# Moving the transposed-row copy out of PSUM from the Vector engine to the Scalar engine in the projection phase, with new ordering for the index turns

A Trainium2 kernel in raw Bass, reviewed for correctness before it was run.

## The reference

~~~python
import numpy as np
import jax
import jax.numpy as jnp
def _softmax(x, axis=-1):
    return jax.nn.softmax(x, axis=axis)
def _gelu(x):
    return jax.nn.gelu(x, approximate=True)
def _silu(x):
    return jax.nn.silu(x)
def _sigmoid(x):
    return jax.nn.sigmoid(x)
def _layernorm(x, axis=-1, eps=1e-05):
    m = jnp.mean(x, axis=axis, keepdims=True)
    v = jnp.var(x, axis=axis, keepdims=True)
    return (x - m) / jnp.sqrt(v + eps)
def _scatter_add(tgt, idx, src, axis=0):
    return tgt.at[idx].add(src)
def _segment_sum(src, seg, n):
    return jax.ops.segment_sum(src, seg, n)
kernel_name = 'mk_gnn_preln_d2_gnn_r8_7b115a'
def setup_inputs(seed: int=0):
    np.random.seed(seed)
    _w = jnp.asarray
    def _rec_inputs():
        import jax
        import jax.numpy as jnp
        _gk = jax.random.key(seed)
        x = -0.0003713 + 1 * jax.random.normal(jax.random.fold_in(_gk, 1), (12500, 128), jnp.float32)
        _s = jax.random.randint(jax.random.fold_in(_gk, 2), (100000,), 0, 12500, jnp.int32)
        _d = jax.random.randint(jax.random.fold_in(_gk, 3), (100000,), 0, 12500, jnp.int32)
        _loop = jnp.arange(12500, dtype=jnp.int32)
        src = jnp.concatenate([_s, _d, _loop])
        dst = jnp.concatenate([_d, _s, _loop])
        _o = jnp.argsort(dst, stable=True)
        src = src[_o]
        dst = dst[_o]
        edge_type_8 = jax.random.randint(jax.random.fold_in(_gk, 13), (212500,), 0, 8, jnp.int32)
        return (x, src, dst, edge_type_8)
    x, src, dst, edge_type_8 = _rec_inputs()
    def _L0_gnn_setup():
        import jax, jax.numpy as jnp
        import numpy as np
        N, E, D, R, H = (12500, 75000, 128, 8, 512)
        def _layernorm(x, g, b, eps=1e-05):
            mu = jnp.mean(x, axis=-1, keepdims=True)
            var = jnp.mean((x - mu) ** 2, axis=-1, keepdims=True)
            return (x - mu) / jnp.sqrt(var + eps) * g + b
        key = jax.random.key(seed)
        ks = jax.random.split(key, 9)
        s = 0.02
        return {'x': jax.random.normal(ks[0], (N, D), dtype=jnp.float32), 'src': jax.random.randint(ks[1], (E,), 0, N, dtype=jnp.int32), 'dst': jax.random.randint(ks[2], (E,), 0, N, dtype=jnp.int32), 'edge_type': jax.random.randint(ks[3], (E,), 0, R, dtype=jnp.int32), 'W_rel': jax.random.normal(ks[4], (R, D, D), dtype=jnp.float32) * s, 'W_self': jax.random.normal(ks[5], (D, D), dtype=jnp.float32) * s, 'b_conv': jnp.zeros((D,), dtype=jnp.float32), 'ln1_g': jnp.ones((D,), dtype=jnp.float32), 'ln1_b': jnp.zeros((D,), dtype=jnp.float32), 'ln2_g': jnp.ones((D,), dtype=jnp.float32), 'ln2_b': jnp.zeros((D,), dtype=jnp.float32), 'W1': jax.random.normal(ks[6], (D, H), dtype=jnp.float32) * s, 'b1': jnp.zeros((H,), dtype=jnp.float32), 'W2': jax.random.normal(ks[7], (H, D), dtype=jnp.float32) * s, 'b2': jnp.zeros((D,), dtype=jnp.float32)}
    _L0_gnn_all = _L0_gnn_setup()
    _L0_gnn_in = {k: v for k, v in _L0_gnn_all.items() if k in ('W_rel', 'W_self', 'b_conv', 'ln1_g', 'ln1_b', 'ln2_g', 'ln2_b', 'W1', 'b1', 'W2', 'b2')}
    del _L0_gnn_all
    def _L1_gnn_setup():
        import jax, jax.numpy as jnp
        import numpy as np
        N = 6250
        E = 75000
        IN = 128
        H = 4
        C = 32
        B = 3
        NEG_SLOPE = 0.2
        key = jax.random.key(seed)
        ks = jax.random.split(key, 6)
        x = jax.random.normal(ks[0], (N, IN), dtype=jnp.float32)
        edge_index = jax.random.randint(ks[1], (2, E), 0, N)
        coeffs_t = jnp.array([0.25, 0.5, 0.25], dtype=jnp.float32)
        glorot_w = float(np.sqrt(2.0) * np.sqrt(6.0 / (H * C + IN)))
        glorot_a = float(np.sqrt(2.0) * np.sqrt(6.0 / (1 + C)))
        lin_weight = jax.random.uniform(ks[2], (B, H * C, IN), jnp.float32, -glorot_w, glorot_w)
        lin_bias = jnp.zeros((B, H * C), dtype=jnp.float32)
        att_src = jax.random.uniform(ks[3], (B, 1, H, C), jnp.float32, -glorot_a, glorot_a)
        att_dst = jax.random.uniform(ks[4], (B, 1, H, C), jnp.float32, -glorot_a, glorot_a)
        return {'x': x, 'edge_index': edge_index, 'coeffs_t': coeffs_t, 'lin_weight': lin_weight, 'lin_bias': lin_bias, 'att_src': att_src, 'att_dst': att_dst}
    _L1_gnn_all = _L1_gnn_setup()
    _L1_gnn_in = {k: v for k, v in _L1_gnn_all.items() if k in ('coeffs_t', 'lin_weight', 'lin_bias', 'att_src', 'att_dst')}
    del _L1_gnn_all
    return {'x': x, 'src': src, 'dst': dst, 'edge_type_8': edge_type_8, 'L0_gnn_W_rel': _L0_gnn_in['W_rel'], 'L0_gnn_W_self': _L0_gnn_in['W_self'], 'L0_gnn_b_conv': _L0_gnn_in['b_conv'], 'L0_gnn_ln1_g': _L0_gnn_in['ln1_g'], 'L0_gnn_ln1_b': _L0_gnn_in['ln1_b'], 'L0_gnn_ln2_g': _L0_gnn_in['ln2_g'], 'L0_gnn_ln2_b': _L0_gnn_in['ln2_b'], 'L0_gnn_W1': _L0_gnn_in['W1'], 'L0_gnn_b1': _L0_gnn_in['b1'], 'L0_gnn_W2': _L0_gnn_in['W2'], 'L0_gnn_b2': _L0_gnn_in['b2'], 'L1_gnn_coeffs_t': _L1_gnn_in['coeffs_t'], 'L1_gnn_lin_weight': _L1_gnn_in['lin_weight'], 'L1_gnn_lin_bias': _L1_gnn_in['lin_bias'], 'L1_gnn_att_src': _L1_gnn_in['att_src'], 'L1_gnn_att_dst': _L1_gnn_in['att_dst']}
def reference(x, src, dst, edge_type_8, L0_gnn_W_rel, L0_gnn_W_self, L0_gnn_b_conv, L0_gnn_ln1_g, L0_gnn_ln1_b, L0_gnn_ln2_g, L0_gnn_ln2_b, L0_gnn_W1, L0_gnn_b1, L0_gnn_W2, L0_gnn_b2, L1_gnn_coeffs_t, L1_gnn_lin_weight, L1_gnn_lin_bias, L1_gnn_att_src, L1_gnn_att_dst):
    import jax
    import jax.numpy as jnp
    def _L0_gnn_ref(x, src, dst, edge_type, W_rel, W_self, b_conv, ln1_g, ln1_b, ln2_g, ln2_b, W1, b1, W2, b2):
        import jax, jax.numpy as jnp
        import numpy as np
        N, E, D, R, H = (12500, 75000, 128, 8, 512)
        def _layernorm(x, g, b, eps=1e-05):
            mu = jnp.mean(x, axis=-1, keepdims=True)
            var = jnp.mean((x - mu) ** 2, axis=-1, keepdims=True)
            return (x - mu) / jnp.sqrt(var + eps) * g + b
        n = x.shape[0]
        xW = jnp.einsum('nd,rde->nre', x, W_rel)
        msg = xW[src, edge_type]
        agg = jax.ops.segment_sum(msg, dst, num_segments=n)
        h = agg + x @ W_self + b_conv
        h = jax.nn.gelu(_layernorm(h, ln1_g, ln1_b), approximate=False)
        x = x + h
        ff = _layernorm(x, ln2_g, ln2_b)
        ff = jax.nn.gelu(ff @ W1 + b1, approximate=False) @ W2 + b2
        return x + ff
    def _L1_gnn_ref(x, edge_index, coeffs_t, lin_weight, lin_bias, att_src, att_dst):
        import jax, jax.numpy as jnp
        import numpy as np
        N = 6250
        E = 75000
        IN = 128
        H = 4
        C = 32
        B = 3
        NEG_SLOPE = 0.2
        W = jnp.einsum('b,boi->oi', coeffs_t, lin_weight)
        bias = jnp.einsum('b,bo->o', coeffs_t, lin_bias)
        a_src = jnp.einsum('b,bqhc->qhc', coeffs_t, att_src)
        a_dst = jnp.einsum('b,bqhc->qhc', coeffs_t, att_dst)
        n = x.shape[0]
        xt = (x @ W.T + bias).reshape(n, H, C)
        alpha_src = jnp.sum(xt * a_src, axis=-1)
        alpha_dst = jnp.sum(xt * a_dst, axis=-1)
        row, col = (edge_index[0], edge_index[1])
        alpha = alpha_src[row] + alpha_dst[col]
        alpha = jax.nn.leaky_relu(alpha, NEG_SLOPE)
        amax = jax.ops.segment_max(alpha, col, num_segments=n)
        ex = jnp.exp(alpha - amax[col])
        denom = jax.ops.segment_sum(ex, col, num_segments=n)
        alpha = ex / (denom[col] + 1e-16)
        msg = xt[row] * alpha[..., None]
        out = jax.ops.segment_sum(msg, col, num_segments=n)
        return out.reshape(n, H * C)
    edge_index = jnp.stack([src, dst])
    h = jnp.maximum(_layernorm(x, axis=-1), 0.0)
    x = x + _L0_gnn_ref(h, src, dst, edge_type_8, L0_gnn_W_rel, L0_gnn_W_self, L0_gnn_b_conv, L0_gnn_ln1_g, L0_gnn_ln1_b, L0_gnn_ln2_g, L0_gnn_ln2_b, L0_gnn_W1, L0_gnn_b1, L0_gnn_W2, L0_gnn_b2)
    h = jnp.maximum(_layernorm(x, axis=-1), 0.0)
    x = x + _L1_gnn_ref(h, edge_index, L1_gnn_coeffs_t, L1_gnn_lin_weight, L1_gnn_lin_bias, L1_gnn_att_src, L1_gnn_att_dst)
    return x
_drawn_inputs = setup_inputs
def setup_inputs(seed=0):
    import zlib
    import numpy as np
    out = dict(_drawn_inputs(seed))
    spreads = {'L0_gnn_b_conv': (0.0, 0.1),
     'L0_gnn_ln1_g': (1.0, 0.2),
     'L0_gnn_ln1_b': (0.0, 0.1),
     'L0_gnn_ln2_g': (1.0, 0.6),
     'L0_gnn_ln2_b': (0.0, 0.8),
     'L0_gnn_b1': (0.0, 0.569),
     'L0_gnn_b2': (0.0, 0.1),
     'L1_gnn_lin_bias': (0.0, 0.1)}
    factors = {'L1_gnn_att_dst': 11.777}
    for name, (base, spread) in spreads.items():
        noise = np.random.default_rng([zlib.crc32(name.encode()), seed]).standard_normal(out[name].shape)
        drawn = base * np.exp(spread * noise) if base else spread * noise
        out[name] = jnp.asarray(drawn.astype(out[name].dtype))
    for name, factor in factors.items():
        out[name] = (out[name] * factor).astype(out[name].dtype)
    return out
~~~

## The kernel before

This version passed the check below.

Parts that the change does not touch are left out, as marked.

~~~python
import concourse.bass as bass
import numpy as np
from concourse import mybir
from contextlib import ExitStack
P = 128
N, E, D, R, H = 12500, 212500, 128, 8, 512
HEADS, HC = 4, 32
BLOCKS = -(-N // P)
TAIL_ROWS = N - (BLOCKS - 1) * P
CHUNKS = 16
GROUP = CHUNKS * P
GROUPS = -(-E // GROUP)
BATCH = 7
BATCHES = BLOCKS // BATCH
SPARE = BATCH
WIDE = 14
ROUNDS = BLOCKS // WIDE
TURNS = 2
FIRST_TURN = 2
EARLY = 6
STORES = 4
STORE_W = STORES * R * D
XT = D + HEADS
HD = HC + 1
RUNS = 4
MAIN = GROUPS - 1
SLOTS = 4
QUAD = 4
SHIFT = 2
AGAIN = 0
PARTS = 4
QUADS = -(-(BLOCKS + SHIFT) // QUAD)
LAG = 2
AHEAD = GROUPS // SLOTS - LAG
BIG = float(2.0 ** 100)
SLICES = (0, 2, 7, 12)
ACT_FROM = SLICES[-1]
EPS = 1e-5
MAGIC = float(0x5F3759DF)
NEWTON = 3
LAST = E - (GROUPS - 1) * GROUP
EVEN = (GROUPS - 1) // 16 * 16
assert AHEAD - 1 == (MAIN - 3) // SLOTS - LAG and (BLOCKS + SHIFT) % QUAD == 0 and BLOCKS % WIDE == 0 and FIRST_TURN + -(-CHUNKS // TURNS) <= WIDE and EARLY < WIDE - 4 and BLOCKS % BATCH == 0 and GROUPS % SLOTS == 0 and BLOCKS % 2 == 0 and (MAIN - 3) % SLOTS == 0
f32, bf16 = mybir.dt.float32, mybir.dt.bfloat16
i16, i32, u32 = mybir.dt.int16, mybir.dt.int32, mybir.dt.uint32
ALU = mybir.AluOpType
ACT = mybir.ActivationFunctionType
AX = mybir.AxisListType
def first_of(n):
    return max(n * QUAD - SHIFT, 0) if isinstance(n, int) else n * QUAD - SHIFT
def seat(g):
    return g % SLOTS if g < SLOTS else (g + 1) % SLOTS
def use_of(g):
    return 1 if g < SLOTS else (g - SLOTS + 1 - (seat(g) or SLOTS)) // SLOTS + 2
class Chain:
    def __init__(self, eng, sem, base=0):
# ... lines 57 to 88 left out
RSQRT_STEPS = 4 + 3 * NEWTON
# ... lines 90 to 99 left out
STATS_STEPS = 2 + RSQRT_STEPS + 1
def stats_steps(nc, chain, stop, rows, stats, mv, var, tmp, rstd, shift):
    v = nc.vector
    n = len(rows)
    stop(chain.eng)
    for j, row in enumerate(rows[:-1]):
# ... lines 106 to 113 left out
def build(nc, x, src, dst, typ, W_rel, W_self, b_conv, g1, b1n, g2, b2n, W1, b1, W2, b2,
          coeffs, lin_w, lin_b, att_src, att_dst, out):
    dram = lambda name, shape, dt=f32: nc.dram_tensor(name, shape, dt).ap()
# ... lines 117 to 120 left out
    with ctx:
        sb = lambda name, shape, dt=f32: ctx.enter_context(nc.sbuf_tensor(name, shape, dt))
        pb = lambda name, shape, dt=f32: ctx.enter_context(nc.psum_tensor(name, shape, dt))
        sem = lambda name: ctx.enter_context(nc.semaphore(name))
# ... lines 125 to 170 left out
        A, Y, X = (sb(name, [P, QUAD, D]) for name in ("A", "Y", "X"))
# ... lines 172 to 176 left out
        G = sb("G", [P, SLOTS, CHUNKS, XT])
        onehot = sb("onehot", [P, CHUNKS, P])
        M = sb("M", [P, CHUNKS, HEADS, HD])
# ... lines 180 to 182 left out
        Z = sb("Z", [P, 5, HEADS])
# ... lines 184 to 207 left out
        linw = s_flat[:, 0:3 * D].rearrange("p (k d) -> p k d", k=3)
        wcomb = s_flat[:, 3 * D:4 * D]
        a8 = s_flat[:, 4 * D:5 * D + 2 * HEADS]
        small = s_flat[:, 5 * D + 2 * HEADS:5 * D + 2 * HEADS + 12]
        linb, atts, acomb, bcomb = small[:, 0:3], small[:, 3:9].rearrange("p (k b) -> p k b", k=2), small[:, 9:11], small[:, 11:12]
        turn = s_flat[:, 5 * D + 24:5 * D + 24 + GROUPS].bitcast(i32)
        xw = g_flat[:, 0:STORE_W].rearrange("p (s n) -> p s n", s=STORES)
        hs = g_flat[:, STORE_W:STORE_W + 2 * D].rearrange("p (s n) -> p s n", s=2)
        hT = g_flat[:, STORE_W + 2 * D:STORE_W + 4 * D].rearrange("p (s n) -> p s n", s=2)
        hid = w_all[:, 0:2 * H].rearrange("p (s n) -> p s n", s=2)
        xt_sbuf = w_all[:, 0:QUAD * XT].rearrange("p (j k) -> p j k", k=XT)
        tT = Y[:, :, :].rearrange("p j d -> p (j d)")
        w_self = w_all[:, R * D:]
        self_row = w_all[:, 0:H].rearrange("p (j d) -> p j d", j=QUAD)
        self_col = w_all[:, H:2 * H]
        agg_flat = agg[:, :, :].rearrange("p b d -> p (b d)")
        S = agg_flat[:, 0:(BLOCKS + 1) * XT].rearrange("p (b k) -> p b k", k=XT)
        w_flat = w_all[:, 0:2 * RUNS * P]
        miss = w_flat[:, 0:RUNS * P].bitcast(bf16).rearrange("p (s j d) -> p s j d", s=2, j=RUNS)
        hit = w_flat[:, RUNS * P:2 * RUNS * P].rearrange("p (j d) -> p j d", j=RUNS)
        prod = w1[:, :].rearrange("p (c q j) -> p c q j", c=CHUNKS, j=RUNS)
        w2_flat = w2[:, :, :].rearrange("p c d -> p (c d)")
        cand = w2_flat[:, 0:256].rearrange("p (j h c) -> p j h c", j=RUNS, h=HEADS)
        in_run = w2_flat[:, 256:384].rearrange("p (s j c) -> p s j c", s=2, j=RUNS)
        off_run = w2_flat[:, 384:512].rearrange("p (s j c) -> p s j c", s=2, j=RUNS)
        keyed = cand[:, :, 0, :]
        compact = m_flat[0:GROUPS, 0:GROUPS]
        e_flat = edge[:, :, :].rearrange("p c q -> p (c q)")
        first4, late, touch, order4 = (e_flat[0:GROUPS, k * QUADS:(k + 1) * QUADS] for k in (0, 1, 2, 4))
        compact4 = e_flat[0:QUADS, 3 * QUADS:4 * QUADS]
        ones = iota1[:, 0:1]
        quad = pb("quad", [P, 2048])
        banks = [quad[:, k * 512:k * 512 + 512] for k in range(4)] + [pb(f"bank{i}", [P, 512])[:, :] for i in range(4, 8)]
        pick_key = banks[5][:, RUNS * 2 * HEADS:RUNS * 2 * HEADS + 2 * CHUNKS].rearrange("p (k c) -> p k c", k=2)
        row_ps = banks[7][:, 0:3 * D].rearrange("p (k d) -> p k d", k=3)
        node_key = banks[7][:, 3 * D:3 * D + 2 * CHUNKS].rearrange("p (k c) -> p k c", k=2)
        rest_key = banks[7][:, 3 * D + 2 * CHUNKS:3 * D + 3 * CHUNKS]
        picks = [onehot[:, :, :], m_flat[:, 0:CHUNKS * P].rearrange("p (a b) -> p a b", b=P)]
        s_const, s_pool, s_load, s_edges, s_weights, s_rows, s_ident = (sem(n) for n in (
            "s_const", "s_pool", "s_load", "s_edges", "s_weights", "s_rows", "s_ident"))
        s_x = [sem(f"s_x{k}") for k in range(ROUNDS)]
        s_early, early_norm = sem("s_early"), sem("early_norm")
        dst_ps = sem("dst_ps")
        edges_ready, idx_set = sem("edges_ready"), sem("idx_set")
        s_edges_set, s_setpe, s_setdve, s_plan = (sem(n) for n in ("s_edges_set", "s_setpe", "s_setdve", "s_plan"))
        c_dve, c_plan = sem("c_dve"), sem("c_plan")
        h_norm, h_ready, hT_ps, hT_sb, xw_ps, xwB_ps, xwA_sb, xwB_sb = (sem(n) for n in (
            "h_norm", "h_ready", "hT_ps", "hT_sb", "xw_ps", "xwB_ps", "xwA_sb", "xwB_sb"))
        s_store = [sem(f"s_store{k}") for k in range(STORES)]
        tables_ready = [sem("tables_ready0"), sem("tables_ready1")]
        idx_ready = [sem("idx_ready0"), sem("idx_ready1")]
        gathered = [[sem(f"gathered{k}_{i}") for i in range(SLOTS)] for k in range(2)]
        last_gathered = [sem(f"last_gathered{k}") for k in range(PARTS)]
        oh_ready, agg_done, c_group = (sem(n) for n in ("oh_ready", "agg_done", "c_group"))
        again_free, again_idx, again_gathered = sem("again_free"), sem("again_idx"), sem("again_gathered")
        again_oh, again_done, c_again = sem("again_oh"), sem("again_done"), sem("c_again")
        c_dense = sem("c_dense")
        agg_set, self_rows, self_t, self_sb, self_ps, self_done = (sem(n) for n in (
            "agg_set", "self_rows", "self_t", "self_sb", "self_ps", "self_done"))
        s_xt, s_mid, s_back, mid_ready, dense_over = (sem(n) for n in ("s_xt", "s_mid", "s_back", "mid_ready", "dense_over"))
        (input_done, y_read, norm2_done, norm3_done, affine_done, gelu_done, t_ps, t_sb, up_ps, up_sb,
         down_ps, xt_ps, xt_sb) = (sem(n) for n in (
             "input_done", "y_read", "norm2_done", "norm3_done", "affine_done", "gelu_done", "t_ps", "t_sb",
             "up_ps", "up_sb", "down_ps", "xt_ps", "xt_sb"))
        idx_turned, state_set, c_att, c_list, c_prep = (sem(n) for n in ("idx_turned", "state_set", "c_att", "c_list", "c_prep"))
        groups, listed = Attention(sem, "group"), Attention(sem, "listed")
        rest_free, rest_idx, rest_gathered = sem("rest_free"), sem("rest_idx"), sem("rest_gathered")
        fin_done, s_out, c_fin = sem("fin_done"), sem("s_out"), sem("c_fin")
        DST_BANKS = (3, 6, 4, 5)
        def turns_of(b):
            n = (b - FIRST_TURN) * TURNS
            return [k for k in range(n, n + TURNS) if 0 <= k < CHUNKS]
        dve_stop, pe_stop, sp_stop, pool_stop, act_stop = (Stops(sem(f"{n}_stop")) for n in ("dve", "pe", "sp", "pool", "act"))
        def load_block(eng, g):
            return eng.value_load(plan[0:1, bass.ds(g, 1), 0:1], min_val=0, max_val=BLOCKS - 1)
        def load_count(eng):
            return eng.value_load(count[0:1, 0:1], min_val=1, max_val=GROUPS)
        def load_rest(eng, i):
            ways = eng.value_load(rest[0:1, 2, bass.ds(i, 1)], min_val=1, max_val=BLOCKS * RUNS)
            passes = eng.value_load(rest[0:1, 3, bass.ds(i, 1)], min_val=0, max_val=GROUPS * BLOCKS * RUNS)
            return ways, passes
        def rest_block(i):
            return rest[0:1, 1, bass.ds(i, 1)]
        def load_redo(eng, i):
            return eng.value_load(redo[0:1, bass.ds(i, 1)], min_val=0, max_val=BLOCKS - QUAD)
        def load_late(eng, i):
            return eng.value_load(redo[0:1, bass.ds(i, 1)], min_val=0, max_val=first_of(AHEAD) - QUAD)
        def load_redo_count(eng):
            return eng.value_load(redo_count[0:1, 0:1], min_val=1, max_val=QUADS)
        def load_rest_group(eng, i):
            return eng.value_load(rest[0:1, 0, bass.ds(i, 1)], min_val=0, max_val=GROUPS - 1)
        def load_rows(eng, lo, hi, done):
            eng.dma_start(x_res[:, lo:hi, :], x[lo * P:hi * P, :].rearrange("(b p) d -> p b d", p=P)).then_inc(done, 16)
# ... lines 301 to 305 left out
        def _(sp):
# ... lines 307 to 329 left out
            for k in range(STORES):
                sp.wait_ge(s_store[k], 16 * len(range(k, BLOCKS, STORES)) + 16)
            sp.sem_inc(tables_ready[0], 1)
            def store_quad(n, lo):
# ... lines 334 to 371 left out
        def _(pool):
# ... lines 373 to 450 left out
            def att_gather(gr, s, first=False):
                pool.wait_ge(idx_ready[1], gr + 1)
                if not first:
                    pool.wait_ge(groups.msg_ready, (gr - SLOTS) * 3 + 3)
                    pool.wait_ge(groups.tail_ready, gr - SLOTS + 1)
# ... lines 456 to 467 left out
        def _(act):
            a = nc.scalar
            load_rows(act, EARLY // 2, EARLY, s_early)
            load_rows(act, EARLY, WIDE - 4, s_x[0])
            load_rows(act, WIDE - 4, WIDE, s_x[0])
            for q in (2, 3):
                load_x(act, q)
            def load_ahead(i, j):
                q = (i + 2) * (WIDE // BATCH) + j // BATCH
                if j % BATCH == 2 and q < BATCHES:
                    if q == BATCHES - 1:
                        act.wait_ge(s_const, 1)
                    load_x(act, q)
                if j == WIDE - 1 and i + 3 == ROUNDS:
                    act.dma_start(x_res[0:TAIL_ROWS, BLOCKS - 1, :], x[(BLOCKS - 1) * P:N, :]).then_inc(s_x[ROUNDS - 1], 16)
            def load_weights(i, j):
                if (i, j) == (1, 0):
                    act.dma_start(w1[:, :], W1).then_inc(s_load, 16)
                if (i, j) == (1, 4):
                    act.dma_start(w2[:, :, :], W2.rearrange("(c p) d -> p c d", p=P)).then_inc(s_load, 16)
                if (i, j) == (1, 6):
                    act.wait_ge(s_const, 2)
                    act.dma_start(linw[:, :, :], lin_w.rearrange("b o i -> o b i")).then_inc(s_load, 16)
                for k, v in enumerate((g1, b1n, b2)):
                    if (i, j) == (2, 4 * k):
                        act.dma_start(rows[:, k + 1, :], v.rearrange("(o d) -> o d", o=1).to_broadcast([P, D])).then_inc(s_load, 16)
                if (i, j) == (3, 0):
                    act.dma_start(coef[:, :], coeffs.rearrange("(o d) -> o d", o=1).to_broadcast([P, 3])).then_inc(s_load, 16)
                with nc.allow_non_contiguous_dma("small columns"):
                    if (i, j) == (3, 4):
                        act.dma_start(cols[:, 0:1], g2.rearrange("(p o) -> p o", o=1)).then_inc(s_load, 16)
                    if (i, j) == (3, 6):
                        act.dma_start(cols[:, 1:2], b2n.rearrange("(p o) -> p o", o=1)).then_inc(s_load, 16)
                    if (i, j) == (4, 0):
                        act.dma_start(b1col[:, :], b1.rearrange("(c p) -> p c", p=P)).then_inc(s_load, 16)
                    if (i, j) == (4, 4):
                        act.dma_start(linb[:, :], lin_b.rearrange("b o -> o b")).then_inc(s_load, 16)
                    if (i, j) == (4, 6):
                        act.dma_start(atts[:, 0, :], att_src.rearrange("b q h c -> (q h c) b")).then_inc(s_load, 16)
                    if (i, j) == (4, 12):
                        act.dma_start(atts[:, 1, :], att_dst.rearrange("b q h c -> (q h c) b")).then_inc(s_load, 16)
            act.sem_inc(xwB_sb, 2)
            def norm(b, s):
                a.activation(hs[:, s, :], x_res[:, bass.ds(b, 1), :].rearrange("p a d -> p (a d)"), ACT.Relu,
                             bias=shift_all[:, bass.ds(b, 1)], scale=rstd_all[:, bass.ds(b, 1)]).then_inc(h_ready, 1)
            def evict_high(b, j):
                s = j % 2
                act.wait_ge(hT_ps, b + 1)
                norm(b + 2, s)
                act.wait_ge(xwB_ps, b + 1)
                act.wait_ge(s_store[b % STORES], b // STORES * 16 + 16)
                a.copy(xw[:, b % STORES, 512:R * D], banks[2 + 3 * s][:, :]).then_inc(xwB_sb, 1)
            act.wait_ge(s_rows, 16)
            act.wait_ge(early_norm, 1)
            act.wait_ge(s_const, 4)
            for s in range(2):
                norm(s, s)
            for i in range(ROUNDS):
                for j in range(WIDE):
                    if (i, j) == (0, EARLY - 2):
                        act.wait_ge(h_norm, 1)
                    if j == WIDE - 2 and i + 1 < ROUNDS:
                        act.wait_ge(h_norm, i + 2)
                    evict_high(i * WIDE + j, j)
                    load_ahead(i, j)
                    load_weights(i, j)
                    if j == BATCH:
                        a.activation(agg[:, i * WIDE:(i + 1) * WIDE, :], rows[:, 0:1, :].to_broadcast([P, WIDE, D]), ACT.Copy).then_inc(agg_set, 1)
            def first_indices(k, slots):
                for s in slots:
                    a.copy(idx[:, s, :], idx_all[:, s, :]).then_inc(idx_ready[k], 1)
            def next_indices(k, gr, s, done):
                act.wait_ge(gathered[k][s], done)
                a.copy(idx[:, s, :], idx_all[:, bass.ds(gr + SLOTS, 1), :].rearrange("p a c -> p (a c)")).then_inc(idx_ready[k], 1)
            act.wait_ge(idx_set, 1)
            act.wait_ge(s_const, 5)
            first_indices(0, range(SLOTS))
            def again_index(i, free):
                group = load_rest_group(act, i)
                act.wait_ge(again_free, free)
                act_stop(act)
                a.copy(idx[:, AGAIN, :], idx_all[:, bass.ds(group, 1), :].rearrange("p a c -> p (a c)")).then_inc(again_idx, 1)
            def load_indices(gr):
                act.wait_ge(gathered[0][seat(gr)], 16 * CHUNKS * (use_of(gr) - 1))
                a.copy(idx[:, seat(gr), :], idx_all[:, gr, :]).then_inc(idx_ready[0], 1)
            act.wait_ge(s_plan, 2)
            n = load_count(act)
            act.wait_ge(gathered[0][AGAIN], 16 * CHUNKS)
            again_index(0, 1)
            for gr in range(SLOTS, 2 * SLOTS - 1):
                load_indices(gr)
            with act.Fori(0, n) as i:
                again_index(i + 1, i + 2)
            act.wait_ge(again_idx, n + 1)
            act_stop(act)
            for gr in range(2 * SLOTS - 1, (LAG + 1) * SLOTS):
                load_indices(gr)
            def row_of(tile, lo, j):
                return tile[:, bass.ds(lo + j, 1), :].rearrange("p a d -> p (a d)")
            def input_norm(n, lo):
                if not isinstance(n, int) or n:
                    act.wait_ge(xt_ps, n)
                act_stop(act)
                for j in range(QUAD):
                    a.activation(Y[:, j, :], row_of(x_res, lo, j), ACT.Relu,
# ... lines 573 to 576 left out
            def turned(n, k, func):
                act.wait_ge(t_ps, n * 2 + k + 1)
                act_stop(act)
                a.activation(tT, banks[0][:, :], func).then_inc(t_sb, 1)
            def forward(n):
                act.wait_ge(y_read, n + 1)
                turned(n, 0, ACT.Copy)
                if not isinstance(n, int) or n:
                    act.wait_ge(s_xt, n * 16)
                for c in range(H // P):
                    act.wait_ge(up_ps, n * (H // P) + c + 1)
                    a.activation(hid[:, c % 2, :], banks[1 + c % 2][:, :], ACT.Gelu, bias=b1col[:, c:c + 1]).then_inc(up_sb, 1)
            def self_scalar(m, count):
# ... lines 590 to 592 left out
                act.wait_ge(self_t, m + 1)
                a.copy(self_col[:, 0:count * P], banks[0][:, 0:count * P]).then_inc(self_sb, 1)
            def quad_scalar(n, lo, last, own):
                if not last:
                    load_indices(n * SLOTS + (LAG + 1) * SLOTS)
                if own:
                    if not isinstance(n, int) or n:
                        act.wait_ge(s_xt, n * 16)
                    self_scalar(n, QUAD)
                    if last:
                        self_scalar(n + 1, BLOCKS - AHEAD * QUAD)
                input_norm(n, lo)
                if not last:
                    load_indices(n * SLOTS + (LAG + 1) * SLOTS + 1)
                first_gelu(n)
                if not last:
                    load_indices(n * SLOTS + (LAG + 1) * SLOTS + 2)
                forward(n)
                if not last and n < AHEAD - 2:
                    load_indices(n * SLOTS + (LAG + 1) * SLOTS + 3)
                turned(n, 1, ACT.Relu)
# ... lines 614 to 623 left out
            def att_scalar(kind, n, k, s):
# ... lines 625 to 629 left out
                act.wait_ge(kind.z_ready, n + 1)
                if kind is groups and (not isinstance(n, int) or n):
                    act.wait_ge(kind.sum_ps, n)
                act_stop(act)
                a.activation(banks[7][:, 0:CHUNKS * HEADS], z[:, :, :].rearrange("p c h -> p (c h)"), ACT.Exp).then_inc(kind.w_ready, 1)
                a.activation(M[:, :, :, HC:HD].rearrange("p c h o -> p c (h o)"), z[:, :, :], ACT.Exp).then_inc(kind.wcol_ready, 1)
                act.wait_ge(kind.wcol_ready, n + 1)
                act_stop(act)
                for c in range(ACT_FROM, CHUNKS):
                    for hd in range(HEADS):
                        ins = a.activation(M[:, c, hd, 0:HC], G[:, s, c, hd * HC:(hd + 1) * HC], ACT.Copy, scale=M[:, c, hd, HC:HD])
                ins.then_inc(kind.tail_ready, 1)
            def listed_index(i, free):
                group = load_rest_group(act, i)
                act.wait_ge(rest_free, free)
                act_stop(act)
                a.copy(idx[:, MAIN % SLOTS, :], idx_all[:, bass.ds(group, 1), :].rearrange("p a c -> p (a c)")).then_inc(rest_idx, 1)
            n = load_count(act)
            listed_index(0, 1)
# ... lines 649 to 656 left out
            act.wait_ge(rest_idx, n + 1)
            act_stop(act)
            first_indices(1, range(MAIN % SLOTS, SLOTS))
            att_scalar(groups, 0, 0, 0)
# ... lines 661 to 669 left out
        def _(dve):
# ... lines 671 to 697 left out
            WIDE_STEPS = 3 + 4 + 4 * NEWTON + 2
            FIRST_STEPS = 1 + 2 * (2 + 4 + 4 * NEWTON + 2)
# ... lines 700 to 708 left out
            norm_columns(c, 0, early_norm, 0, EARLY)
            dve.wait_ge(s_x[0], 32)
            dve_stop(dve)
            first_stats(c, EARLY, WIDE)
            def rest_stats(c, j):
                if j < 0:
                    first_means(c, EARLY, WIDE)
                    rsqrt_head(c, EARLY, WIDE)
                else:
                    rsqrt_newton(c, EARLY, WIDE)
                if j == NEWTON - 1:
                    norm_columns(c, 0, h_norm, EARLY, WIDE)
                    assert c.n == FIRST_STEPS, (c.n, FIRST_STEPS)
            def more_stats(i, j):
                base = i * WIDE_STEPS + FIRST_STEPS
                if j < 4:
                    lo, hi = (0, 4, 8, 12, WIDE)[j:j + 2]
                    if j == 0:
                        dve.wait_ge(s_x[i + 1], 16 * (WIDE // BATCH + (1 if i + 2 == ROUNDS else 0)))
                        dve_stop(dve)
                    for k in range(lo, hi - 1):
                        block_stats(i + 1, k)
                    ins = v.bn_stats(stats[:, hi - 1, :], x_res[:, bass.ds((i + 1) * WIDE + hi - 1, 1), :].rearrange("p a d -> p (a d)"))
                    if j == 3:
                        Chain(dve, c_dve, base).beside(ins)
                if j == 4:
                    dve.wait_ge(c_dve, base + 1)
                    dve_stop(dve)
                if j in (4, 5):
                    for k in range((j - 4) * (WIDE // 2), (j - 3) * (WIDE // 2)):
                        ins = v.bn_aggr(mv[:, k, :], stats[:, k, :])
                    Chain(dve, c_dve, base).beside(ins)
                if j == 6:
                    dve.wait_ge(c_dve, base + 3)
                    dve_stop(dve)
                    rsqrt_head(Chain(dve, c_dve, base + 3))
                if j in (7, 8, 9):
                    rsqrt_newton(Chain(dve, c_dve, base + 7 + 4 * (j - 7)))
                if j == 10:
                    norm_columns(Chain(dve, c_dve, base + 7 + 4 * NEWTON), i + 1, h_norm)
            dve.sem_inc(xwA_sb, 2)
            def turned(b, s, turns):
                dve.wait_ge(hT_ps, b + 1)
                dve_stop(dve)
                for n, k in enumerate(turns):
                    piece = banks[7 * s][:, P + n * GROUPS:P + (n + 1) * GROUPS]
                    ins = v.tensor_copy(idx_all[:, 0:GROUPS, :].rearrange("p g c -> p c g")[:, k, :], piece)
                    if k == CHUNKS - 1:
                        ins.then_inc(idx_set, 1)
                v.tensor_copy(hT[:, s, :], banks[7 * s][:, 0:P]).then_inc(hT_sb, 1)
            def evict_low(b, s):
                dve.wait_ge(xw_ps, b + 1)
                dve.wait_ge(s_store[b % STORES], b // STORES * 16 + 16)
                v.tensor_copy(xw[:, b % STORES, 0:512], banks[1 + 3 * s][:, :]).then_inc(xwA_sb, 1)
            def low_round(i, j, turns, more, last):
                if not last:
                    turned(i * WIDE + j + 1, 1 - j % 2, turns)
                for k in more:
                    more_stats(i, k)
                evict_low(i * WIDE + j, j % 2)
            turned(0, 0, [])
            rest_stats(c, -1)
            for j in range(NEWTON):
                turned(j + 1, 1 - j % 2, [])
                rest_stats(c, j)
                evict_low(j, j % 2)
            FIRST_MORE = {NEWTON: (0, 1), NEWTON + 1: (2, 3)}
            for j in range(NEWTON, WIDE):
                low_round(0, j, [], FIRST_MORE.get(j, (j - 1,)), False)
            for i in range(1, ROUNDS - 1):
                for j in range(WIDE):
                    low_round(i, j, [], (j,), False)
            for j in range(WIDE):
                low_round(ROUNDS - 1, j, turns_of(j + 1), (), j == WIDE - 1)
            dve.wait_ge(s_pool, 10)
            ch = Chain(dve, c_plan)
            for q in range(CHUNKS // 4):
                dve.wait_ge(dst_ps, q + 1)
                dve_stop(dve)
                ch.beside(v.tensor_copy(dst16[:, :, :].rearrange("p g c -> p c g")[:, 4 * q:4 * q + 4, :],
                                        banks[DST_BANKS[q]][:, 0:4 * GROUPS].rearrange("p (c g) -> p c g", c=4)))
            ch.beside(v.tensor_reduce(spanc[:, 1:2], dst_flat, AX.X, ALU.max))
            ch.beside(v.tensor_reduce(spanc[:, 0:1], dst_flat[:, 0:LAST], AX.X, ALU.min))
            ch.beside(v.tensor_reduce(spanc[:, 4:5], dst_flat[:, LAST:], AX.X, ALU.min))
            ch.step(v.tensor_scalar(spanc[:, 5:6], iotap[0:GROUPS, :], float(GROUPS - 1), float(1 << 20), ALU.is_equal, ALU.mult))
            ch.step(v.tensor_tensor(spanc[:, 4:5], spanc[:, 4:5], spanc[:, 5:6], ALU.add))
            ch.step(v.tensor_tensor(spanc[:, 0:1], spanc[:, 0:1], spanc[:, 4:5], ALU.min))
            ch.step(v.tensor_tensor(spani[:, :], spanc[:, 1:2], spanc[:, 0:1], ALU.subtract))
            ch.step(v.tensor_scalar(spani[:, :], spani[:, :], 7, None, ALU.arith_shift_right))
            ch.step(v.tensor_scalar(spanc[:, 2:3], spani[:, :], 1.0, None, ALU.add))
            dve.sem_inc(s_setdve, 1)
            ch.step(v.tensor_copy(spani[:, :], spanc[:, 0:1]))
# ... lines 801 to 876 left out
            PREP = c.n
# ... lines 878 to 917 left out
            def norm_row(k, j, row):
                return v.tensor_scalar(A[:, j, :], row, rstd3[k][:, j:j + 1], shift3[k][:, j:j + 1], ALU.mult, ALU.add)
            rows_ps = lambda k: row_ps[:, k:k + 1, :].to_broadcast([P, QUAD, D])
            quad_chain = lambda n, done: Chain(dve, c_dense, n * DENSE + done)
            DENSE = STATS_STEPS * 3 + QUAD + 6
# ... lines 923 to 933 left out
            def quad_second(n, lo):
                c = quad_chain(n, STATS_STEPS + QUAD + 1)
                if not isinstance(n, int) or n:
                    dve.wait_ge(s_mid, n * 16)
                dve_stop(dve)
# ... lines 939 to 980 left out
            def add_listed():
                RPASS, RHEAD = 15, 2
# ... lines 983 to 1067 left out
            STEPS = dict(prep=9, scores=2, nodes=11, edges=6, merge=3)
            PASS = sum(STEPS.values())
# ... lines 1070 to 1150 left out
            START = STEPS["prep"] * 2 + STEPS["scores"]
            dve.wait_ge(c_prep, PREP + 1)
            dve.wait_ge(tables_ready[1], 1)
            RPASS, RHEAD = PASS + 16, 2
# ... lines 1155 to 1200 left out
            def finish(n, lo, tile, stored):
                f = S[:, bass.ds(lo, QUAD), :].rearrange("p b (h k) -> p b h k", h=HEADS)
                c = Chain(dve, c_fin, n * 3)
                if stored is not None:
                    dve.wait_ge(s_out, stored)
                dve_stop(dve)
# ... lines 1207 to 1211 left out
            def round_of(c, gr, s, k, first, last, landed, done=None):
                nodes(groups, c, gr, gr, first)
                if done is not None:
                    finish(done, first_of(done), A, done * 16 if not isinstance(done, int) or done else None)
                if landed:
                    scores(groups, c, (s + 1) % SLOTS, 1 - k, landed)
                edges(groups, c, gr, s, k, (lambda: merge(groups, c, gr - 1, gr - 1, last, 1 - k)) if last is not None else (lambda: None))
            first = load_block(dve, 0)
            c = at(0)
            round_of(c, 0, 0, 0, first, None, (gathered[1][1], 16 * CHUNKS))
            prepare(groups, c, row_of(nkey_all, 2), row_of(run_all, 2), 0)
            MISSED = STEPS["merge"]
            def four_rounds(i, done):
                last = load_block(dve, i * SLOTS)
                for s in range(SLOTS):
                    gr = i * SLOTS + s + 1
                    c = Chain(dve, c_att, gr * PASS + START - MISSED)
                    first = load_block(dve, gr)
                    round_of(c, gr, (s + 1) % SLOTS, (s + 1) % 2, first, last,
                             (gathered[1][(s + 2) % SLOTS], i * (16 * CHUNKS) + 16 * CHUNKS * (1 + (s + 2) // SLOTS)), done if s == 1 else None)
                    prepare(groups, c, row_of(nkey_all, gr + 2), row_of(run_all, gr + 2), (s + 1) % 2)
                    assert c.n == PASS
                    last = first
            for i in range(0, LAG):
                four_rounds(i, None)
            dve.wait_ge(s_back, 16 * -(-BLOCKS // (2 * WIDE)))
            four_rounds(LAG, 0)
            for i in range(LAG + 1, (MAIN - 3) // SLOTS):
                four_rounds(i, i - LAG)
            for gr in (MAIN - 2, MAIN - 1):
                c = Chain(dve, c_att, gr * PASS + START - MISSED - (STEPS["prep"] if gr == MAIN - 1 else 0))
                last, first = load_block(dve, gr - 1), load_block(dve, gr)
                round_of(c, gr, gr % SLOTS, gr % 2, first, last,
                         (gathered[1][(gr + 1) % SLOTS], 16 * CHUNKS * ((gr + 1) // SLOTS + 1)) if gr + 1 < MAIN else None,
                         AHEAD - 1 if gr == MAIN - 1 else None)
            merge(groups, c, MAIN - 1, MAIN - 1, first, (MAIN - 1) % 2)
            n = load_redo_count(dve)
            with dve.Fori(0, n) as i:
                finish(i + AHEAD, load_late(dve, i + 1), Y, i * 16 + 16 * AHEAD)
            finish(n + AHEAD, first_of(AHEAD), X, None)
        @block.tensor
        def _(pe):
            t = nc.tensor
            pe.wait_ge(s_ident, 2)
            pe.wait_ge(s_weights, 32)
            pe_stop(pe)
            def turn_rows(b, s, turns):
                pe.wait_ge(h_ready, b + 1)
                if turns:
                    pe.wait_ge(edges_ready, 4)
                    pe_stop(pe)
                for n, k in enumerate(turns):
                    t.transpose(banks[7 * s][:, P + n * GROUPS:P + (n + 1) * GROUPS], by_chunk(key_flat, k),
                                ident[0:GROUPS, 0:GROUPS])
                t.transpose(banks[7 * s][:, 0:P], hs[:, s, :], ident[:, :]).then_inc(hT_ps, 1)
            def products(b, s):
                pe.wait_ge(hT_sb, b + 1)
                pe.wait_ge(xwA_sb, b + 1)
                pe.wait_ge(xwB_sb, b + 1)
                t.matmul(banks[2 + 3 * s][:, :], hT[:, s, :], w_all[:, 512:1024], start=True, stop=True).then_inc(xwB_ps, 1)
                t.matmul(banks[1 + 3 * s][:, :], hT[:, s, :], w_all[:, 0:512], start=True, stop=True).then_inc(xw_ps, 1)
            turn_rows(0, 0, [])
            with pe.Fori(0, ROUNDS - 1) as i:
                for j in range(WIDE):
                    turn_rows(i * WIDE + j + 1, (j + 1) % 2, [])
                    products(i * WIDE + j, j % 2)
            for j in range(WIDE):
                b = (ROUNDS - 1) * WIDE + j
                if j + 1 < WIDE:
                    turn_rows(b + 1, (j + 1) % 2, turns_of(j + 1))
                products(b, j % 2)
            for q in range(CHUNKS // 4):
                if q == 2:
                    pe.wait_ge(xwA_sb, BLOCKS + 2)
                    pe.wait_ge(xwB_sb, BLOCKS + 2)
                    pe_stop(pe)
                for c in range(4):
                    ins = t.transpose(banks[DST_BANKS[q]][:, c * GROUPS:(c + 1) * GROUPS], by_chunk(dst_flat, 4 * q + c), ident[0:GROUPS, 0:GROUPS])
                ins.then_inc(dst_ps, 1)
            ng = GROUPS
            pe.wait_ge(xwB_sb, BLOCKS + 2)
            pe.wait_ge(s_pool, 10)
            pe.wait_ge(s_setdve, 1)
            pe_stop(pe)
            t.matmul(banks[1][:, 0:GROUPS], spanc[:, 0:1].to_broadcast([GROUPS, P]), ident[0:GROUPS, 0:GROUPS], start=True, stop=True).then_inc(s_setpe, 1)
            pe.wait_ge(s_setdve, 2)
            t.matmul(banks[2][0:QUADS, 0:1], late, ones[0:ng, :], start=True, stop=True)
            t.transpose(banks[0][0:ng, 0:P], span[:, :], ident[:, :]).then_inc(s_setpe, 1)
            pe.wait_ge(s_setdve, 3)
            t.matmul(banks[0][0:QUADS, 8:9], later[0:QUADS, 0:QUADS], quad_col[:, 0:1], start=True, stop=True)
            t.matmul(banks[0][0:ng, 0:2], later[0:ng, 0:ng], spanc[:, 6:8], start=True, stop=True).then_inc(s_setpe, 1)
            pe.wait_ge(s_setdve, 4)
            for q, col in enumerate((10, 3, 5, 9)):
# ... lines 1305 to 1309 left out
            def add_edges(n, s, k, landed, picked=oh_ready, summed=agg_done):
                pe.wait_ge(picked, n + 1)
                for c in range(CHUNKS):
                    if c % (CHUNKS // len(landed)) == 0:
                        pe.wait_ge(*landed[c * len(landed) // CHUNKS])
                        pe_stop(pe)
                    ins = t.matmul(banks[5 + k][:, 0:D], picks[k][:, c, :], G[:, s, c, 0:D], start=(c == 0), stop=(c == CHUNKS - 1))
# ... lines 1317 to 1352 left out
            def down(n, c):
                pe.wait_ge(up_sb, n * (H // P) + c + 1)
                for j in range(QUAD):
                    ins = t.matmul(banks[3][:, j * D:(j + 1) * D], hid[:, c % 2, j * P:(j + 1) * P], w2[:, c, :],
                                   start=(c == 0 and j == 0), stop=(c == H // P - 1 and j == QUAD - 1))
                return ins
            def forward(n):
                flip(norm2_done, n * QUAD + QUAD)
# ... lines 1361 to 1473 left out
_INS = ["x", "src", "dst", "edge_type_8", "L0_gnn_W_rel", "L0_gnn_W_self", "L0_gnn_b_conv", "L0_gnn_ln1_g", "L0_gnn_ln1_b",
        "L0_gnn_ln2_g", "L0_gnn_ln2_b", "L0_gnn_W1", "L0_gnn_b1", "L0_gnn_W2", "L0_gnn_b2", "L1_gnn_coeffs_t",
        "L1_gnn_lin_weight", "L1_gnn_lin_bias", "L1_gnn_att_src", "L1_gnn_att_dst"]
def kernel(**inputs):
# ... lines 1478 to 1483 left out
    for name in _INS:
        a = _np.ascontiguousarray(inputs[name])
        arrays[f"in_{name}"] = a
        args.append(nc.dram_tensor(f"in_{name}", a.shape, _mybir.dt.from_np(a.dtype), kind="ExternalInput").ap())
    out = nc.dram_tensor("out_0", (N, D), _mybir.dt.float32, kind="ExternalOutput").ap()
    build(nc, *args, out)
    r = _run(nc, [arrays], core_ids=[0])
    return r.results[0]["out_0"]
~~~

## The change

The projection loop transposes each normalised block on the PE and copies it from bank 0 or 7 into `hT` before the two weight matmuls. The change gives that copy to ACT through `turned_rows`, one block ahead of `evict_high`, so that DVE keeps only the statistics, the low-half evictions and the index turns. DVE's index copies used to be covered by `hT_sb`, so a new semaphore `idx_turns` tells the PE when their PSUM columns may be written again.

~~~diff
--- before.py
+++ after.py
@@ -246,9 +246,9 @@
         s_const, s_pool, s_load, s_edges, s_weights, s_rows, s_ident = (sem(n) for n in (
             "s_const", "s_pool", "s_load", "s_edges", "s_weights", "s_rows", "s_ident"))
         s_x = [sem(f"s_x{k}") for k in range(ROUNDS)]
         s_early, early_norm = sem("s_early"), sem("early_norm")
-        dst_ps = sem("dst_ps")
+        dst_ps, idx_turns = sem("dst_ps"), sem("idx_turns")
         edges_ready, idx_set = sem("edges_ready"), sem("idx_set")
         s_edges_set, s_setpe, s_setdve, s_plan = (sem(n) for n in ("s_edges_set", "s_setpe", "s_setdve", "s_plan"))
         c_dve, c_plan = sem("c_dve"), sem("c_plan")
         h_norm, h_ready, hT_ps, hT_sb, xw_ps, xwB_ps, xwA_sb, xwB_sb = (sem(n) for n in (
@@ -509,20 +509,28 @@
             act.sem_inc(xwB_sb, 2)
             def norm(b, s):
                 a.activation(hs[:, s, :], x_res[:, bass.ds(b, 1), :].rearrange("p a d -> p (a d)"), ACT.Relu,
                              bias=shift_all[:, bass.ds(b, 1)], scale=rstd_all[:, bass.ds(b, 1)]).then_inc(h_ready, 1)
+            def turned_rows(b, s):
+                act.wait_ge(hT_ps, b + 1)
+                if b >= 2:
+                    act.wait_ge(xw_ps, b - 1)
+                act_stop(act)
+                a.copy(hT[:, s, :], banks[7 * s][:, 0:P]).then_inc(hT_sb, 1)
             def evict_high(b, j):
                 s = j % 2
-                act.wait_ge(hT_ps, b + 1)
                 norm(b + 2, s)
+                if b + 1 < BLOCKS:
+                    turned_rows(b + 1, 1 - s)
                 act.wait_ge(xwB_ps, b + 1)
                 act.wait_ge(s_store[b % STORES], b // STORES * 16 + 16)
                 a.copy(xw[:, b % STORES, 512:R * D], banks[2 + 3 * s][:, :]).then_inc(xwB_sb, 1)
             act.wait_ge(s_rows, 16)
             act.wait_ge(early_norm, 1)
             act.wait_ge(s_const, 4)
             for s in range(2):
                 norm(s, s)
+            turned_rows(0, 0)
             for i in range(ROUNDS):
                 for j in range(WIDE):
                     if (i, j) == (0, EARLY - 2):
                         act.wait_ge(h_norm, 1)
@@ -747,16 +755,19 @@
                 if j == 10:
                     norm_columns(Chain(dve, c_dve, base + 7 + 4 * NEWTON), i + 1, h_norm)
             dve.sem_inc(xwA_sb, 2)
             def turned(b, s, turns):
+                if not turns:
+                    return
                 dve.wait_ge(hT_ps, b + 1)
                 dve_stop(dve)
                 for n, k in enumerate(turns):
                     piece = banks[7 * s][:, P + n * GROUPS:P + (n + 1) * GROUPS]
                     ins = v.tensor_copy(idx_all[:, 0:GROUPS, :].rearrange("p g c -> p c g")[:, k, :], piece)
                     if k == CHUNKS - 1:
                         ins.then_inc(idx_set, 1)
-                v.tensor_copy(hT[:, s, :], banks[7 * s][:, 0:P]).then_inc(hT_sb, 1)
+                    elif n == len(turns) - 1:
+                        ins.then_inc(idx_turns, 1)
             def evict_low(b, s):
                 dve.wait_ge(xw_ps, b + 1)
                 dve.wait_ge(s_store[b % STORES], b // STORES * 16 + 16)
                 v.tensor_copy(xw[:, b % STORES, 0:512], banks[1 + 3 * s][:, :]).then_inc(xwA_sb, 1)
@@ -1258,8 +1269,10 @@
             def turn_rows(b, s, turns):
                 pe.wait_ge(h_ready, b + 1)
                 if turns:
                     pe.wait_ge(edges_ready, 4)
+                    if turns[0] >= 2 * TURNS:
+                        pe.wait_ge(idx_turns, turns[0] // TURNS - 1)
                     pe_stop(pe)
                 for n, k in enumerate(turns):
                     t.transpose(banks[7 * s][:, P + n * GROUPS:P + (n + 1) * GROUPS], by_chunk(key_flat, k),
                                 ident[0:GROUPS, 0:GROUPS])
~~~

## The check

The check is the build for the chip, then a run in the instruction-level simulator with its race detector on. The run must end, and the outputs must be finite and agree with the reference within bounds. The ways it can end:

A. it passes
B. a data race: two accesses to the same memory (SBUF, PSUM or DRAM) that nothing orders, a PSUM bank conflict among them
C. a semaphore race: a wait that different increments can meet, or an increment or clear that is not ordered with a wait and can change what the wait sees
D. deadlock or hang: instructions wait on each other for ever, whether the build finds the cycle, the simulator stops, or the run times out
E. NaN or inf turns up in an output or on the way
F. wrong values: finite, but they differ from the reference by more than the check allows
G. a read of memory that was never written or still holds another tile's data, or an access out of bounds
H. the build refuses the kernel: no space, an operand or instruction that the hardware rules do not allow, or a check of the builder such as low-precision accumulation
I. the chip stops the program with an error

## The review, before the run

**`hT` in SBUF.** ACT writes it and PE `products` reads it after `pe.wait_ge(hT_sb, b + 1)`. For reuse of a slot, `turned_rows(b)` waits `xw_ps >= b - 1`. The low matmul of block b-2 posts that value and is the second of its pair, so both reads of the slot are over. Blocks 0 and 1 need no wait. Safe.

**`hs`.** `norm(b + 2, s)` lost its own `hT_ps` wait. `turned_rows(b)` ran earlier on ACT and waited `hT_ps >= b + 1`. Block 0 is covered by the call before the loop, and block 97 by the call inside `evict_high(96)`. Safe.

**Columns 0:128 of banks 0 and 7.** PE overwrites them at `turn_rows(b + 2)`, after `products(b)` waited for `hT_sb >= b + 1`. Safe.

**Progress.**
- At start, norm 0 feeds transpose 0, and `turned_rows(0)` posts `hT_sb` = 1.
- `evict_high(b)` then needs transpose b+1, whose norm was issued one trip earlier, and `products(b-1)`.
- `products(b-1)` needs `evict_low(b-3)`, because `xwA_sb` starts at 2.
- The `h_norm` wait before `evict_high(4)` needs DVE only through `evict_low(1)` and the Newton steps.
- No cycle appears.

**Counts.** `hT_sb` gets 98 increments, all from ACT. The turns cover local blocks 2 to 9 of the last round, m = 0..7. `idx_turns` gets seven increments (m = 0..6), and m = 7 posts `idx_set` instead. PE waits for `m - 1` from m = 2 on, at most 6, so the turn in the same bank two blocks earlier has been read. Each of these semaphores has one incrementing engine.

**Later reuse.** The plan matmuls and gathers come after the final `xwA_sb`/`xwB_sb` waits or the completed stores. `idx_all` is still published by `idx_set` after the last in-order DVE copy. No shape, dtype or arithmetic changes.

**Sharing of a bank by three engines: least trust.** A turn block puts the `hT` transpose in columns 0:128 and two index pieces in 128:336 of one bank (GROUPS = 104). Before, DVE read all of it, and its last copy posted `hT_sb`, so PE's next use of the bank followed every read. Now ACT posts `hT_sb` while DVE reads the rest.

The new wait stands under `if turns:`. Local block 10 has no turns, so `turn_rows(10)` writes `banks[0][:, 0:P]` without looking at `idx_turns`. DVE's reads of bank 0 for local block 8 must then be ordered some other way:
- PE's previous wait, in `products(8)`, is `xwA_sb >= 9` counted locally, which proves only `evict_low(6)`.
- DVE's order is `evict_low(6)`, `turned(8)`, `evict_low(7)`, so that wait does not cover `turned(8)`.
- The `idx_turns` wait at block 9 is for 6, which covers blocks 2 to 7.
- The new `hT_sb` comes from ACT and says nothing of DVE.

A PE write and DVE reads in bank 0 are therefore unordered, although their columns are disjoint. Block 11 against block 9 in bank 7 has the same hole: `products(9)` proves only `evict_low(7)`, while `turned(9)` comes after it.

Further, in every turn block ACT's `a.copy(hT[:, s, :], banks[7 * s][:, 0:P])` and DVE's piece copies wait on the same `hT_ps` value and read one bank with nothing between them. The Trainium skill's page "PSUM — Partial Sum Buffer" counts any two engines in one bank and quadrant as a collision, disjoint columns and two reads included.

By byte addresses alone all is ordered, so the result turns on whether the detector judges PSUM by bank. The values should be right in either case. The PE is probably slow enough that DVE finishes first at block 10, but a detector working from ordering would not credit that.

Chances: A 36, B 56, C 2, D 2, E 0.5, F 1.5, G 1, H 0.5, I 0.5.

Forecast: B

## The result

The version failed with a data race.

~~~text
PsumBankConflict: PSUM bank conflict (core 0): DVE READ(quad) and the earlier Activation READ(quad) both use PSUM bank 0, partitions 0-31, and nothing orders them: the earlier instruction is Activation instruction #295 and engine DVE is only synchronized with Activation instructions through #291. Two engines may not access one 2048-byte PSUM bank within the same 32-partition quadrant at the same time, reads included and whether or not their bytes overlap (here partitions 0-127 on Activation and 0-127 on DVE): the bank is one single-ported RAM per partition and the hardware does not arbitrate. On trn2 the NEFF runs to completion and NRT reports TRAINIUM_NC_ERROR_TYPE_PSUM_COLLISION (NRT_EXEC_COMPLETED_WITH_ERR, code 1004), a colliding read can return corrupted data and a colliding Activation or DVE write is mostly dropped; measured for every pairing of a PE write, an Activation read or write and a DVE read or write in one block, clean across quadrants and across banks. Order the two with a semaphore wait, or put them on different banks. (neuron-cc's scheduler fences such pairs, in a pass concourse does not run; Tile serializes the accesses to each PSUM bank.)
Prior Instruction I-12147 : ACT TensorCopy out=[dt.float32@G_set+4352:[[8448, 128], [1, 128]]] in=[dt.float32@quad_set:[[2048, 128], [1, 128]]]  update:S[hT_sb]++1
Current Instruction I-17298 : DVE TensorCopy out=[dt.int32@idx_all_set:[[1728, 128], [16, 104]]] in=[dt.float32@quad_set+128:[[2048, 128], [1, 104]]] 
~~~

## The repair

A later version passed the same check. Against the failing version:

~~~diff
--- before.py
+++ after.py
@@ -242,19 +242,19 @@
         row_ps = banks[7][:, 0:3 * D].rearrange("p (k d) -> p k d", k=3)
         node_key = banks[7][:, 3 * D:3 * D + 2 * CHUNKS].rearrange("p (k c) -> p k c", k=2)
         rest_key = banks[7][:, 3 * D + 2 * CHUNKS:3 * D + 3 * CHUNKS]
         picks = [onehot[:, :, :], m_flat[:, 0:CHUNKS * P].rearrange("p (a b) -> p a b", b=P)]
         s_const, s_pool, s_load, s_edges, s_weights, s_rows, s_ident = (sem(n) for n in (
             "s_const", "s_pool", "s_load", "s_edges", "s_weights", "s_rows", "s_ident"))
         s_x = [sem(f"s_x{k}") for k in range(ROUNDS)]
         s_early, early_norm = sem("s_early"), sem("early_norm")
         dst_ps, idx_turns = sem("dst_ps"), sem("idx_turns")
-        edges_ready, idx_set = sem("edges_ready"), sem("idx_set")
+        edges_ready = sem("edges_ready")
         s_edges_set, s_setpe, s_setdve, s_plan = (sem(n) for n in ("s_edges_set", "s_setpe", "s_setdve", "s_plan"))
         c_dve, c_plan = sem("c_dve"), sem("c_plan")
         h_norm, h_ready, hT_ps, hT_sb, xw_ps, xwB_ps, xwA_sb, xwB_sb = (sem(n) for n in (
             "h_norm", "h_ready", "hT_ps", "hT_sb", "xw_ps", "xwB_ps", "xwA_sb", "xwB_sb"))
         s_store = [sem(f"s_store{k}") for k in range(STORES)]
         tables_ready = [sem("tables_ready0"), sem("tables_ready1")]
         idx_ready = [sem("idx_ready0"), sem("idx_ready1")]
         gathered = [[sem(f"gathered{k}_{i}") for i in range(SLOTS)] for k in range(2)]
         last_gathered = [sem(f"last_gathered{k}") for k in range(PARTS)]
@@ -541,19 +541,19 @@
                     load_weights(i, j)
                     if j == BATCH:
                         a.activation(agg[:, i * WIDE:(i + 1) * WIDE, :], rows[:, 0:1, :].to_broadcast([P, WIDE, D]), ACT.Copy).then_inc(agg_set, 1)
             def first_indices(k, slots):
                 for s in slots:
                     a.copy(idx[:, s, :], idx_all[:, s, :]).then_inc(idx_ready[k], 1)
             def next_indices(k, gr, s, done):
                 act.wait_ge(gathered[k][s], done)
                 a.copy(idx[:, s, :], idx_all[:, bass.ds(gr + SLOTS, 1), :].rearrange("p a c -> p (a c)")).then_inc(idx_ready[k], 1)
-            act.wait_ge(idx_set, 1)
+            act.wait_ge(idx_turns, CHUNKS // TURNS)
             act.wait_ge(s_const, 5)
             first_indices(0, range(SLOTS))
             def again_index(i, free):
                 group = load_rest_group(act, i)
                 act.wait_ge(again_free, free)
                 act_stop(act)
                 a.copy(idx[:, AGAIN, :], idx_all[:, bass.ds(group, 1), :].rearrange("p a c -> p (a c)")).then_inc(again_idx, 1)
             def load_indices(gr):
                 act.wait_ge(gathered[0][seat(gr)], 16 * CHUNKS * (use_of(gr) - 1))
@@ -752,27 +752,24 @@
                     rsqrt_head(Chain(dve, c_dve, base + 3))
                 if j in (7, 8, 9):
                     rsqrt_newton(Chain(dve, c_dve, base + 7 + 4 * (j - 7)))
                 if j == 10:
                     norm_columns(Chain(dve, c_dve, base + 7 + 4 * NEWTON), i + 1, h_norm)
             dve.sem_inc(xwA_sb, 2)
             def turned(b, s, turns):
                 if not turns:
                     return
-                dve.wait_ge(hT_ps, b + 1)
+                dve.wait_ge(hT_sb, b + 1)
                 dve_stop(dve)
                 for n, k in enumerate(turns):
                     piece = banks[7 * s][:, P + n * GROUPS:P + (n + 1) * GROUPS]
                     ins = v.tensor_copy(idx_all[:, 0:GROUPS, :].rearrange("p g c -> p c g")[:, k, :], piece)
-                    if k == CHUNKS - 1:
-                        ins.then_inc(idx_set, 1)
-                    elif n == len(turns) - 1:
-                        ins.then_inc(idx_turns, 1)
+                ins.then_inc(idx_turns, 1)
             def evict_low(b, s):
                 dve.wait_ge(xw_ps, b + 1)
                 dve.wait_ge(s_store[b % STORES], b // STORES * 16 + 16)
                 v.tensor_copy(xw[:, b % STORES, 0:512], banks[1 + 3 * s][:, :]).then_inc(xwA_sb, 1)
             def low_round(i, j, turns, more, last):
                 if not last:
                     turned(i * WIDE + j + 1, 1 - j % 2, turns)
                 for k in more:
                     more_stats(i, k)
@@ -1260,24 +1257,25 @@
             with dve.Fori(0, n) as i:
                 finish(i + AHEAD, load_late(dve, i + 1), Y, i * 16 + 16 * AHEAD)
             finish(n + AHEAD, first_of(AHEAD), X, None)
         @block.tensor
         def _(pe):
             t = nc.tensor
             pe.wait_ge(s_ident, 2)
             pe.wait_ge(s_weights, 32)
             pe_stop(pe)
-            def turn_rows(b, s, turns):
+            def turn_rows(b, s, turns, turned_before=0):
                 pe.wait_ge(h_ready, b + 1)
                 if turns:
                     pe.wait_ge(edges_ready, 4)
-                    if turns[0] >= 2 * TURNS:
-                        pe.wait_ge(idx_turns, turns[0] // TURNS - 1)
+                if turned_before:
+                    pe.wait_ge(idx_turns, turned_before)
+                if turns or turned_before:
                     pe_stop(pe)
                 for n, k in enumerate(turns):
                     t.transpose(banks[7 * s][:, P + n * GROUPS:P + (n + 1) * GROUPS], by_chunk(key_flat, k),
                                 ident[0:GROUPS, 0:GROUPS])
                 t.transpose(banks[7 * s][:, 0:P], hs[:, s, :], ident[:, :]).then_inc(hT_ps, 1)
             def products(b, s):
                 pe.wait_ge(hT_sb, b + 1)
                 pe.wait_ge(xwA_sb, b + 1)
                 pe.wait_ge(xwB_sb, b + 1)
@@ -1285,19 +1283,19 @@
                 t.matmul(banks[1 + 3 * s][:, :], hT[:, s, :], w_all[:, 0:512], start=True, stop=True).then_inc(xw_ps, 1)
             turn_rows(0, 0, [])
             with pe.Fori(0, ROUNDS - 1) as i:
                 for j in range(WIDE):
                     turn_rows(i * WIDE + j + 1, (j + 1) % 2, [])
                     products(i * WIDE + j, j % 2)
             for j in range(WIDE):
                 b = (ROUNDS - 1) * WIDE + j
                 if j + 1 < WIDE:
-                    turn_rows(b + 1, (j + 1) % 2, turns_of(j + 1))
+                    turn_rows(b + 1, (j + 1) % 2, turns_of(j + 1), min(max(j - FIRST_TURN, 0), CHUNKS // TURNS))
                 products(b, j % 2)
             for q in range(CHUNKS // 4):
                 if q == 2:
                     pe.wait_ge(xwA_sb, BLOCKS + 2)
                     pe.wait_ge(xwB_sb, BLOCKS + 2)
                     pe_stop(pe)
                 for c in range(4):
                     ins = t.transpose(banks[DST_BANKS[q]][:, c * GROUPS:(c + 1) * GROUPS], by_chunk(dst_flat, 4 * q + c), ident[0:GROUPS, 0:GROUPS])
                 ins.then_inc(dst_ps, 1)
~~~

## Which parts matter

Each of these was run through the same check:

- the repair without its part at lines 251 to 251 (from `edges_ready, idx_set = sem("edges_ready"), sem("idx_set")`) of the failing version: passed the check
- only the part of the repair at lines 761 to 761 (from `dve.wait_ge(hT_ps, b + 1)`) of the failing version: failed with a data race ("PsumBankConflict: PSUM bank conflict (core 0): PE WRITE(quad) and the earlier DVE READ(quad) both use PSUM bank 0, partitions 0-31, and nothing orders them: the earlier instruction is DVE instruction #446 and engine PE is only synchronized with DVE instructions through #444. Two engines may not access one 2048-byte PSUM bank within the same 32-partition quadrant at the same time, reads included and whether or not their bytes overlap (here partitions 0-127 on DVE and 0-127 on PE): the bank is one single-ported RAM per partition and the hardware does not a")
- the repair without its part at lines 1273 to 1294 (from `if turns[0] >= 2 * TURNS:`) of the failing version: failed with a data race ("PsumBankConflict: PSUM bank conflict (core 0): PE WRITE(quad) and the earlier DVE READ(quad) both use PSUM bank 0, partitions 0-31, and nothing orders them: the earlier instruction is DVE instruction #446 and engine PE is only synchronized with DVE instructions through #444. Two engines may not access one 2048-byte PSUM bank within the same 32-partition quadrant at the same time, reads included and whether or not their bytes overlap (here partitions 0-127 on DVE and 0-127 on PE): the bank is one single-ported RAM per partition and the hardware does not a")
- only the part of the repair at lines 550 to 550 (from `act.wait_ge(idx_set, 1)`) of the failing version: failed with a data race, as before
- only the part of the repair at lines 766 to 769 (from `if k == CHUNKS - 1:`) of the failing version: failed with a data race, as before
- only the part of the repair at lines 1269 to 1269 (from `def turn_rows(b, s, turns):`) of the failing version: failed with a data race, as before

## Why

**The fault.** In a turn block, PE puts up to three transposes into one bank. Two are index pieces, at columns 128 to 335. The third is the `hT` transpose at columns 0 to 127, which posts `hT_ps`. Before the change DVE alone read that bank, in program order.

After the change two engines read it:
- ACT, in `turned_rows`: `act.wait_ge(hT_ps, b + 1)`, then `a.copy(hT[:, s, :], banks[7 * s][:, 0:P])`.
- DVE, in `turned`: `dve.wait_ge(hT_ps, b + 1)`, then the `piece` copies.

Both wait for the same value of `hT_ps`, and nothing orders one after the other.

**How the message comes about.** The DVE operand is `quad_set+128` with 104 columns, and its output `idx_all_set` has no offset. That is n = 0, k = 0, the first piece of local block 2 in the last round, so b = 86 and s = 0.

The ACT output `G_set+4352` is STORE_W + 2·128 = 4096 + 256, slot 0 of `hT`. DVE's wait for `hT_ps` >= 87 reaches ACT through `pe.wait_ge(h_ready, b + 1)`, which proves only `norm(86)`. The compute instructions that follow on ACT are:
1. `turned_rows(85)`
2. the high eviction of block 84
3. `norm(87)`
4. `turned_rows(86)`

That is four steps, and the message says #295 against #291. Counting ACT's compute instructions and DMA starts from the top also makes `norm(86)` the 291st: 87 norms, 85 row copies, 84 evictions, 6 `agg` writes and 29 DMAs. This takes `load_x`, whose body is left out, as one DMA.

**The second fault behind it.** `hT_sb` used to be posted by DVE's last copy, so it also told PE that the pieces had been read. Now ACT posts it. The replacement wait on `idx_turns` stands under `if turns:`, and local block 10 has no turns.

Before it writes bank 0 for block 10, PE has waited in `products(8)`. That proves only `evict_low(6)`, because `xwA_sb` starts at 2. DVE's next two instructions are the two pieces of block 8, in the same bank. This fits "DVE instruction #446 and engine PE is only synchronized with DVE instructions through #444". Block 11 against block 9 in bank 7 has the same shape; no run reports it.

**The repair.**
- `dve.wait_ge(hT_sb, b + 1)` makes DVE read after ACT's copy has completed. Alone, it changes the message to the PE-write/DVE-read one. It therefore removes the reported conflict but is not sufficient.
- Lines 1273 to 1294 wait for `turned_before` whether or not the block has turns. The value is min(max(j − 2, 0), 8), so block 10 waits for 7 and block 11 for 8. Without these lines the repair fails with the same second message, so they are needed too.
- Line 1269 only gives `turn_rows` the argument.
- Lines 766 to 769 let the eighth turn post `idx_turns` as well. Before, the total was seven, so a wait for 8 could never be met.
- Line 550 follows, since `idx_set` then has no increment. Omitting 550 or 766 to 769 from the repair: not run.
- Dropping the declaration at line 251 is tidying: the repair passed without it.

Lines 550, 766 to 769 and 1269 each failed alone, as before. The repair is a cure: both waits are real completion orders.

**Not settled.** No run shows whether the failing version's values would have been right, or what the extra DVE wait costs in time.

## On a chip

It can do harm on a chip: the Trainium skill's page "PSUM — Partial Sum Buffer" reports that a ScalarE read and a VectorE read of one bank and quadrant, made to overlap on trn2, raised `PSUM_COLLISION` (status 1004) on every execute, and that colliding readers mostly get wrong data. Here both engines are released by the same semaphore value, so overlap is possible, but no chip run of this kernel is shown.

## The review in hindsight

The forecast, B, was right. The deciding step was to treat the bank, and not the columns, as the thing to order, and then to ask which engine's progress `hT_sb` now proves.

The reported pair is the one under "Further": "ACT's `a.copy(hT[:, s, :], banks[7 * s][:, 0:P])` and DVE's piece copies wait on the same `hT_ps` value". The pair placed first, PE's write for block 10 against DVE's reads for block 8, is the second message, which shows once the DVE wait is repaired. Its count of `products(8)` proving only `evict_low(6)` agrees with the gap from #444 to #446.

There is one matter of order and one flaw. The read/read pair occurs in every turn block, from the first one on, so it deserved first place. And "The values should be right in either case" need not hold on a chip: the page the review cites says colliding reads mostly return wrong data.

## What to carry to other kernels

When a copy out of PSUM moves to another engine, list every other reader and writer of the same bank: two engines released by one semaphore value, with nothing ordering them, can collide in a bank and quadrant even when both only read and their columns are disjoint. Then ask what the moved semaphore used to prove about the old engine, and find each later writer that relied on it. A replacement wait placed under the condition that makes the new work is missing on the first trips after that work ends, so check the trips that reuse the bank just past the last one.
